# A change to a kernel

A Trainium2 kernel in raw Bass. Each change is traced through the code before it is run; then its result is given, and at the end why.

## The inputs

The reference program's inputs, by name, type and shape:

~~~text
L0_attn_x: float32 [4, 1024, 128]
L0_attn_Wq: float32 [128, 128]
L0_attn_bq: float32 [128]
L0_attn_Wk: float32 [128, 128]
L0_attn_bk: float32 [128]
L0_attn_Wv: float32 [128, 128]
L0_attn_bv: float32 [128]
L0_attn_Wo: float32 [128, 128]
L0_attn_bo: float32 [128]
L0_attn_rel_key: float32 [256, 8]
L0_ffn_w1_w: float32 [512, 128]
L0_ffn_w1_s: float32 [512]
L0_ffn_w2_w: float32 [512, 128]
L0_ffn_w2_s: float32 [512]
L0_ffn_h1_w: float32 [512, 512]
L0_ffn_h1_s: float32 [512]
L0_ffn_h2_w: float32 [512, 512]
L0_ffn_h2_s: float32 [512]
L0_ffn_w3_w: float32 [128, 512]
L0_ffn_w3_s: float32 [128]
~~~

## The kernel

This version passes the check below. Parts that the changes do not touch are left out, as marked.

~~~python
import concourse.bass as bass
from concourse import mybir
from contextlib import ExitStack
F32 = mybir.dt.float32
F32R = mybir.dt.float32r
BF16 = mybir.dt.bfloat16
ALU = mybir.AluOpType
ACT = mybir.ActivationFunctionType
AX = mybir.AxisListType
B, S, E = 4, 1024, 128
HD, H = 8, 16
P = 256
HID = 512
TOK = B * S
BLK = 128
NB = S // BLK
HG = 4
UNITS = B * H // HG
PARTS = 3
ROWS = PARTS * PARTS * HD
KROWS = 96
EPS = 1e-5
SCALE = float(HD) ** -0.5
# ... lines 24 to 29 stand in the diff
    [(2, 2, 2, 0), (3, 3, 2, 2)],
    [(6, 6, 1, 0), (7, 7, 1, 1), (2, 6, 1, 2), (3, 7, 1, 3)],
    [(4, 4, 2, 0), (5, 5, 2, 2)],
    [(0, 5, 2, 0), (0, 3, 1, 2), (4, 7, 1, 3)],
# ... lines 34 to 42 left out
MOVED = {1: 0, 2: 2, 4: 4, NG - 1: 0}
FAR = [2 * i for i in range(8)]
NEAR = [2 * i + 3 for i in range(8)]
EVENW, ODDW = 16, 7
EVENB = 8 * EVENW + 2
TCOLS = 4 * BLK
SLOTS = 3
SCOLS = 2 * TCOLS
PBUFS = 4
UH = 2 * HG
NU = B * H // UH
HPS = HG // 2
# ... lines 55 to 57 left out
QB = UH * NB
RCH = SCOLS // QB
FILL = BLK // RCH
MCH = 2
MASKS = FILL // MCH
BG = H // HG
DROW = B * H * S
FC = 512
NC = S // FC
NT = FC // 128
NZ = 4
# ... lines 69 to 77 stand in the diff
    return isinstance(u, int) and u == 0
def ap(handle, offset, dims):
    return bass.AP(handle, offset, dims)
def wait_alone(eng, sem, value, passed):
    eng.wait_ge(sem, value)
    eng.sem_inc(passed, 1)
# ... lines 84 to 87 left out
def statistics(nc, dve, st, mv, rs, src, chain, at, alone):
# ... lines 89 to 91 left out
    wait_alone(dve, chain, at, alone)
# ... lines 93 to 95 left out
    dve.wait_ge(chain, at + 1)
    nc.vector.tensor_scalar(rs[:, :], mv[:, :, 1], EPS, None, ALU.add).then_inc(chain, 1)
def normalised(nc, dve, ffn, n, which, src):
    at = n * PRE + 6 + 5 * which
    dve.wait_ge(ffn.r_sd, n * 2 + which + 1)
    nc.vector.reciprocal(ffn.rs[:, :], ffn.rs[:, :]).then_inc(ffn.r_dv, 1)
    dve.wait_ge(ffn.r_dv, at)
    for t in range(NB):
        last = nc.vector.tensor_scalar(ffn.y[:, t, :], src[:, t, :], ffn.mv[:, t, 0:1], ffn.rs[:, t:t + 1],
                                       ALU.subtract, ALU.mult)
    last.then_inc(ffn.r_dv, 1)
def attention_ffn(nc, x, Wq, bq, Wk, bk, Wv, bv, Wo, bo, rel, w1, s1, w2, s2, h1, sh1, h2, sh2, w3, s3, out):
    with ExitStack() as ctx:
        ctx.enter_context(nc.allow_non_contiguous_dma(reason="small parameters"))
        build(nc, ctx, x, Wq, bq, Wk, bk, Wv, bv, Wo, bo, rel, w1, s1, w2, s2, h1, sh1, h2, sh2, w3, s3, out)
def build(nc, ctx, x, Wq, bq, Wk, bk, Wv, bv, Wo, bo, rel, w1, s1, w2, s2, h1, sh1, h2, sh2, w3, s3, out):
    def sb(name, shape, dt=F32, where=ctx):
        return where.enter_context(nc.sbuf_tensor(name, shape, dt))
    def ps(name, shape, where=ctx):
        return where.enter_context(nc.psum_tensor(name, shape, F32))
    def sem(name):
        return ctx.enter_context(nc.semaphore(name))
    q_dram = nc.dram_tensor("q_dram", [PARTS, HD, B * H, S], BF16, kind="Internal")
    qr_dram = nc.dram_tensor("qr_dram", [PARTS, HD, B * H, S], BF16, kind="Internal")
    k_dram = nc.dram_tensor("k_dram", [HD, PARTS, B * H, S], BF16, kind="Internal")
# ... lines 121 to 124 left out
    ident = sb("ident", [128, 128])
# ... lines 126 to 129 left out
    s1_c, s2_c, sh1_c, sh2_c = (sb(n, [128, HC]) for n in ("s1_c", "s2_c", "sh1_c", "sh2_c"))
    s3_c = sb("s3_c", [128, 1])
    WEIGHTS = [("w1", w1, HC, E), ("w2", w2, HC, E), ("h1", h1, HC, HID), ("h2", h2, HC, HID), ("w3", w3, 1, HID)]
    a_small = sem("a_small")
    a_wl = [sem(f"a_wl{n}") for n in range(len(WEIGHTS))]
    def load_weight(n):
        nc.sync.dma_start(ffn.nat[n][:, :, :], WEIGHTS[n][1].rearrange("(r p) c -> p r c", p=128)).then_inc(a_wl[n], 16)
    flags = sb("flags", [1, 2], mybir.dt.int32)
    operands = ExitStack()
    q_sb = [sb(f"q_sb{p}", [KROWS, HG * S], BF16, operands) for p in range(2)]
    ffn = First()
    ffn.loaded = a_wl
    rows = ExitStack()
    ffn.y = sb("y", [128, NB, 128], F32, rows)
    ffn.oT = sb("oT", [128, S], F32, rows)
    ffn.x1T_hi = sb("x1T_hi", [128, S], F32R, rows)
    ffn.x1_first = sb("x1_first", [128, NB, 128], F32, rows)
    rows.close()
    sb("y_room", [128, NB, 128], F32, rows)
    ffn.x1T_lo = sb("x1T_lo", [128, S], F32R, rows)
    rows.close()
    q_rows = sb("q_rows", [ROWS, UH * S], BF16, operands)
    k_sb = [sb(f"k_sb{p}", [KROWS, HG * S], BF16, operands) for p in range(2)]
    v_sb = [sb(f"v_sb{p}", [128, NB, HG * 32], F32, operands) for p in range(2)]
    even = ExitStack()
    even_b = sb("even_b", [128, EVENB * BLK], F32, even)
    even.close()
    one = ExitStack()
    wq_sb, wk_sb, wv_sb = (sb(n, [128, 128], F32, one) for n in ("wq_sb", "wk_sb", "wv_sb"))
    rel_n = sb("rel_n", [128, P // 128, HD], F32, one)
    pads = sb("pads", [128, 2, 512], BF16, one)
    rel_s = sb("rel_s", [HD, P], F32, one)
    rel_r = sb("rel_r", [HD, P], F32, one)
    rel_p = sb("rel_p", [HD, PARTS, P], BF16, one)
    x_all = sb("x_all", [128, TOK], F32, one)
    xh = sb("xh", [128, NB, 128], F32, one)
    stats = sb("stats", [128, NB, 6], F32, one)
# ... lines 167 to 180 stand in the diff
    hmask = sb("hmask", [128, 2 * GAP], F32, one)
    hneg = sb("hneg", [128, 2 * GAP], F32, one)
    k_ext = sb("k_ext", [128, 2], F32, one)
    k_sel = sb("k_sel", [128, 2, 2 * GAP], F32, one)
    gap_max = sb("gap_max", [128, B], F32, one)
    gap_one = sb("gap_one", [128, 1], F32, one)
# ... lines 187 to 192 stand in the diff
    q_turned = sb("q_turned", [128, PARTS, S], BF16, one)
# ... lines 194 to 200 stand in the diff
    s_gtr = sem("s_gtr")
    s_gs = sem("s_gs")
    s_gst = sem("s_gst")
    s_gld = sem("s_gld")
# ... lines 205 to 221 left out
    s_rst = sem("s_rst")
# ... lines 223 to 229 left out
    s_vst = sem("s_vst")
    s_every = sem("s_every")
    s_wabs, s_wany = sem("s_wabs"), sem("s_wany")
    s_qst, s_kst, s_mst = sem("s_qst"), sem("s_kst"), sem("s_mst")
# ... lines 234 to 242 left out
    sp = nc.sync
    def load_rows(u, half):
        width = S // 2
        for copy in range(PARTS):
            to = ap(q_rows, copy * (UH * S) + half * width, [[PARTS * UH * S, PARTS * HD], [S, UH], [1, width]])
            sp.dma_start(to, ap(qr_dram, u * (UH * S) + half * width,
                                [[DROW, PARTS * HD], [S, UH], [1, width]])).then_inc(t_qr[half], 16)
    def load_q(u, hg):
# ... lines 251 to 256 stand in the diff
        own = PARTS * HD
        for copy in range(PARTS):
            sp.dma_start(k_sb[hg][copy * own:(copy + 1) * own, :],
                         ap(k_dram, (u * 2 + hg) * (HG * S), [[DROW, own], [1, HG * S]])).then_inc(t_k[hg], 16)
    def turned_view(to, part):
        return to[:, part, :].rearrange("p (r i) -> p r i", i=NB)
    def untouched_view(got, part):
        return got[:, part, :].rearrange("p (i r) -> p r i", i=NB)
    def sync_one(sp):
        def tokens(b):
            sp.dma_start(x_all[:, b * S:(b + 1) * S].rearrange("p (t e) -> p t e", e=E),
                         ap(x.tensor, b * (S * E), [[E, 128], [128 * E, NB], [1, E]])).then_inc(s_xin, 16)
        tokens(0)
        sp.dma_start(rel_n[:, :, :], ap(rel.tensor, 0, [[HD, 128], [128 * HD, P // 128], [1, HD]])).then_inc(s_relt, 16)
        for dst, src in ((wq_sb[:, :], Wq), (wk_sb[:, :], Wk), (wv_sb[:, :], Wv)):
# ... lines 272 to 282 stand in the diff
        sp.wait_ge(s_gst, 32)
        sp.dma_start(g_ext[:, :], ap(gx_dram, 0, [[0, H], [3, HD], [1, 3]])).then_inc(s_gld, 16)
        sp.wait_ge(s_pool, 3)
        sp.dma_start(rel_w[0:ROWS, 0:P], ap(g_dram, 0, [[0, PARTS], [P, HD * PARTS], [1, P]])).then_inc(s_rw, 16)
        sp.dma_start(rel_w[0:ROWS, P:P + BLK],
                     ap(g_dram, 0, [[0, PARTS], [P, HD * PARTS], [1, BLK]])).then_inc(s_rw, 16)
# ... lines 289 to 292 left out
        for p in range(2):
            for rows, dst, which in ((ROWS + MPARTS, q_sb[p], 0), (ROWS, k_sb[p], 1)):
                n = KROWS - rows
                sp.dma_start(ap(dst, rows * (HG * S), [[HG * S, n], [512, HG * S // 512], [1, 512]]),
# ... lines 297 to 307 stand in the diff
        def store(b, to, rows, part, got, done):
            sp.dma_start(ap(to, rows[0] * part + b * (H * S), [[S, H], [rows[1], HD], [1, S]]),
                         got[:, part, :]).then_inc(done, 16)
        def turned(b, part):
            sp.wait_ge(s_turned, b * PARTS + part + 1)
            store(b, qr_dram, (HD * DROW, DROW), part, q_turned, s_rst)
# ... lines 314 to 325 stand in the diff
                store(b, k_dram, (DROW, PARTS * DROW), part, k_parts, s_kst)
                if not last:
                    turned(b, part)
        batches(batch)
        shift(B - 1)
        for part in range(PARTS):
            turned(B - 1, part)
        sp.wait_ge(s_qst, 16 * PARTS * B)
        sp.wait_ge(s_rst, 16 * PARTS * B)
        sp.wait_ge(s_kst, 16 * PARTS * B)
        sp.wait_ge(s_mst, 16 * B)
        sp.wait_ge(s_gap, B + 3)
    def gpsimd_one(pool):
# ... lines 339 to 341 left out
        step(nc.gpsimd.memset(ident[:, :], 0.0), 1)
        step(nc.gpsimd.affine_select(out=ident[:, :], in_=ident[:, :], compare_op=ALU.not_equal, fill=1.0,
                                     base=0, pattern=[[-1, 128]], channel_multiplier=1), 2)
        step(nc.gpsimd.memset(rel_w[64:KROWS, :], 0.0), 3)
        step(nc.gpsimd.memset(hmask[:, :], 1.0), 4)
        step(nc.gpsimd.affine_select(out=hmask[:, :], in_=hmask[:, :], compare_op=ALU.is_ge, fill=0.0,
                                     base=0, pattern=[[0, 2], [-HD, GAP]], channel_multiplier=1), 5)
        step(nc.gpsimd.affine_select(out=hmask[:, :], in_=hmask[:, :], compare_op=ALU.is_ge, fill=0.0,
                                     base=HD - 1, pattern=[[0, 2], [HD, GAP]], channel_multiplier=-1), 6)
        step(nc.gpsimd.memset(hneg[:, :], 0.0), 7)
        step(nc.gpsimd.memset(gap_one[:, :], 0.0), 8)
        nc.gpsimd.memset(pads[:, 0, :], 0.0)
        step(nc.gpsimd.memset(pads[:, 1, :], 1.0), 9)
        for p in range(2):
# ... lines 356 to 361 stand in the diff
                if b > 0 and part == 0:
                    pool.wait_ge(s_rst, 16 * PARTS * b)
                nc.gpsimd.tensor_copy(turned_view(q_turned, part), untouched_view(q_parts, part)).then_inc(s_turned, 1)
            if b == 1:
# ... lines 366 to 372 stand in the diff
        def layernorm(b, first, meanwhile=None):
            tile = lambda t: x_all[:, b * S + t * E:b * S + (t + 1) * E] if isinstance(b, int) \
                else x_all[:, bass.ds(b * S + t * E, E)]
            dve.wait_ge(s_xin, b * 16 + 16)
# ... lines 377 to 384 left out
            nc.vector.tensor_scalar(var_e[:, :], mv[:, :, 1], EPS, None, ALU.add).then_inc(s_ln, 1)
# ... lines 386 to 390 left out
            nc.vector.scalar_tensor_tensor(out=nmr[:, :], in0=mv[:, :, 0], scalar=-1.0, in1=rstd[:, :],
                                           op0=ALU.mult, op1=ALU.mult).then_inc(s_ln, 1)
            dve.wait_ge(s_ln, b * LNS + 5)
            if not first:
                dve.wait_ge(s_tr, b * 2)
            for t in range(NB):
                last = nc.vector.tensor_scalar(xh[:, t, :], tile(t), rstd[:, t:t + 1], nmr[:, t:t + 1],
                                               ALU.mult, ALU.add)
            last.then_inc(s_xh, 1)
        def gap(b):
            dve.wait_ge(s_u, b * 2 + 2)
            nc.vector.tensor_reduce(out=gap_max[GAP:GAP + H, bass.ds(b, 1)], in_=p_tr[GAP:GAP + H, :], op=ALU.max,
                                    axis=AX.X).then_inc(s_gap, 1)
        def shift_rest(b):
            dve.wait_ge(s_mneg, b * 2 + 2)
# ... lines 406 to 416 stand in the diff
        def low_k(b):
            dve.wait_ge(s_mid, b * 2 + 2)
            nc.vector.tensor_tensor(k_parts[:, 2, :], k_rest[:, :], k_parts[:, 1, :], ALU.subtract).then_inc(s_low, 1)
        def batch(b, first, last_batch):
            if not last_batch:
                layernorm(b + 1, False, None if first else lambda: gap(b - 1))
            else:
                gap(b - 1)
            if not first:
# ... lines 426 to 430 left out
            if first:
                dve.wait_ge(s_gld, 16)
            nc.vector.tensor_tensor(k_ext[:, :], k_ext[:, :], g_ext[:, 0:2], ALU.add).then_inc(s_kx, 1)
# ... lines 434 to 436 left out
            if not first:
                dve.wait_ge(s_u, b * 2)
            for e in range(2):
                last = nc.vector.tensor_scalar(k_sel[:, e, :], hmask[:, :], k_ext[:, e:e + 1], None, ALU.mult)
            last.then_inc(s_sel, 1)
            dve.wait_ge(s_qf, b + 1)
            nc.vector.scalar_tensor_tensor(out=own[:, :], in0=kf[:, :], scalar=g_ext[:, 2:3], in1=qf[:, :],
                                           op0=ALU.add, op1=ALU.mult).then_inc(s_own, 1)
# ... lines 445 to 455 left out
        rel_t = p_v[0:HD, 0:P]
# ... lines 457 to 464 left out
        dve.wait_ge(s_gs, 5)
        nc.vector.tensor_tensor(rel_r[:, :], rel_s[:, :], rel_p[:, 0, :], ALU.subtract).then_inc(s_gs, 1)
        dve.wait_ge(s_gs, 6)
        nc.vector.tensor_copy(rel_p[:, 1, :], rel_r[:, :]).then_inc(s_gs, 1)
# ... lines 469 to 475 stand in the diff
        batches(batch)
        dve.wait_ge(s_wabs, CHECKS)
        nc.vector.tensor_scalar(low_max[:, :], low_max[:, :], 0.0, None, ALU.is_gt).then_inc(s_wany, 1)
        gap(B - 1)
# ... lines 480 to 482 left out
        nc.vector.tensor_reduce(out=gap_one[GAP:GAP + H, :], in_=gap_max[GAP:GAP + H, :], op=ALU.max,
# ... lines 484 to 486 left out
        shift_rest(B - 1)
        low_q(B - 1)
        dve.wait_ge(s_gsum, 1)
# ... lines 490 to 495 stand in the diff
                dve.wait_ge(s_low, B * 2 - 1)
            nc.vector.tensor_copy(turned_view(q_turned, part), untouched_view(q_parts, part)).then_inc(s_turned, 1)
        dve.wait_ge(s_gap, B + 3)
        dve.wait_ge(s_low, B * 2)
    def scalar_one(act):
# ... lines 501 to 503 left out
        def transposed(b, first):
            if not first:
# ... lines 506 to 508 left out
                nc.scalar.activation(xT[:, j * 512:(j + 1) * 512], p_tr[:, j * 512:(j + 1) * 512],
                                     ACT.Identity).then_inc(s_xT, 1)
        def low_bits(i):
# ... lines 512 to 519 stand in the diff
        def batch(b, first, last_batch):
            if not first and not last_batch:
                root(b + 1)
            act.wait_ge(s_q, b + 1)
            if not first:
                act.wait_ge(s_rest, b * 2)
                act.wait_ge(s_u, b * 2)
            nc.scalar.activation(qf[:, :], p_q[:, :], ACT.Identity, bias=bq_c[:, 0:1]).then_inc(s_qf, 1)
            act.wait_ge(s_k, b + 1)
# ... lines 529 to 534 stand in the diff
            nc.scalar.activation(q_pos[:, :], qf[:, :], ACT.Relu).then_inc(s_pos, 1)
            if last_batch:
                for c in range(FIRST_BEFORE):
                    copy_act(act, "even", c)
            if not first:
                act.wait_ge(s_turned, b * PARTS)
                act.wait_ge(s_qst, b * (16 * PARTS))
                act.wait_ge(s_kst, b * (16 * PARTS))
            nc.scalar.activation(q_parts[:, 0, :], qf[:, :], ACT.Identity).then_inc(s_hi, 1)
            act.wait_ge(s_kf, b + 1)
            nc.scalar.activation(k_parts[:, 0, :], kf[:, :], ACT.Identity).then_inc(s_hi, 1)
            act.wait_ge(s_rest, b * 2 + 1)
# ... lines 547 to 567 stand in the diff
        act.wait_ge(s_vst, B)
    def tensor_one(pe):
        pe.wait_ge(s_pool, 2)
        def transposes(b, first):
# ... lines 572 to 574 left out
            elif not first:
# ... lines 576 to 578 left out
            for t in range(NB):
                last = nc.tensor.transpose(p_tr[:, t * 128:(t + 1) * 128], xh[:, t, :], ident[:, :])
                if t % 4 == 3:
                    last.then_inc(s_tr, 1)
        def project_qk(b, first):
            pe.wait_ge(s_xT, b * 2 + 2)
            for bank, w, done, left in ((p_q, wq_sb, s_q, s_qf), (p_k, wk_sb, s_k, s_kf)):
                if not first:
# ... lines 587 to 590 left out
                last.then_inc(done, 1)
        def project_v(b, first):
            if not first:
                pe.wait_ge(s_vst, b)
# ... lines 595 to 598 left out
        def bound(b):
# ... lines 600 to 602 left out
            for j in range(2):
                c = slice(j * 512, (j + 1) * 512)
# ... lines 605 to 607 left out
        def batch(b, first, last_batch):
# ... lines 609 to 638 left out
        nc.tensor.matmul(p_tr[0:1, 128:256], low_any[:, :], ident[:, :], start=True, stop=True).then_inc(s_gsum, 1)
# ... lines 640 to 642 left out
        pe.wait_ge(s_vst, B)
    pone.close()
    one.close()
    t_cd = sem("t_cd")
    t_ca = sem("t_ca")
    sync_far, gpsimd_far, tensor_far, vector_far = \
        largest_scores(nc, sem, ident, rel_w, flags, q_sb, q_dram, k_dram, m_dram, r_dram, [(t_ca, FILL)])
    two = ExitStack()
    even = ExitStack()
# ... lines 652 to 667 left out
    t_alone = sem("t_alone")
# ... lines 669 to 672 left out
    t_rel = sem("t_rel")
    t_far = sem("t_far")
    t_near = sem("t_near")
# ... lines 676 to 700 left out
    PARTS_OF = {3: [(0, 0, 1), (1, 0, 1)], 4: [(2, 0, 2)], 5: [(2, 2, 2)]}
# ... lines 702 to 711 left out
        hg, k = divmod(k, per)
# ... lines 713 to 717 left out
    def set_of(m):
        g, hg, _ = step(m * HPS)
        return g, hg
    def entries(u):
        got = []
        for k in range(STEPS):
            got.append(("scores", u * STEPS + k))
            if k in ODD_AT:
                got.append(("odd", u * FILL + ODD_AT[k]))
            if k in EVEN_AT and u < NU - 1:
                got.append(("even", (u + 1) * FILL + EVEN_AT[k]))
            if ffn_at(u, k) is not None:
                got.append(("ffn", ffn_at(u, k)))
# ... lines 731 to 736 stand in the diff
        SLOT_OF[entry] = 1 + at % 2
        BEFORE[entry] = opening[at - 2] if at >= 2 else None
    order = [e for u in range(NU) for e in entries(u)]
    for at, entry in enumerate(order):
        SLOT_OF[entry] = at % SLOTS
# ... lines 742 to 748 stand in the diff
    for at, (kind, c) in enumerate(fills):
        CA[kind, c] = sum(by_act(*e) for e in fills[:at + 1])
        CD[kind, c] = at + 1 - CA[kind, c]
    REL = {e: at + 1 for at, e in enumerate(fills)}
    def freed(eng, entry):
        before = BEFORE[entry]
# ... lines 755 to 770 left out
        else:
            eng.wait_ge(t_cd, CD[before])
    def room_free(eng, m):
        if m >= 2:
            eng.wait_ge(s_turned, PARTS * B)
            eng.wait_ge(s_qst, 16 * PARTS * B)
            eng.wait_ge(s_kst, 16 * PARTS * B)
        if m == 3:
            eng.wait_ge(s_mst, 16 * B)
    def filled(eng, entry):
        eng.wait_ge(t_cd, CD[entry])
        eng.wait_ge(t_ca, CA[entry])
    def fill_views(kind, c, slot):
        r = (c % FILL) * RCH
        got = p_s[slot][:, :].rearrange("p (r h i) -> p h i r", h=UH, i=NB)
        if kind == "odd":
            to = odd_b[:, :].rearrange("p (h i r) -> p h i r", h=UH, i=ODDW)
            return to[:, :, :, r:r + RCH], got[:, :, 1:, :]
        got = p_s[slot][:, :].rearrange("p (r q) -> p q r", q=QB)
        return ap(even_b, NEAR[0] * BLK + r, [[EVENB * BLK, 128], [2 * BLK, QB], [1, RCH]]), got
    def masks(pool, u, m):
        r = m * MCH * RCH
        filled(pool, ("even", u * FILL + (m + 1) * MCH - 1))
        blocks = [[EVENB * BLK, 128], [2 * BLK, QB], [1, MCH * RCH]]
        far, near = (ap(even_b, kind[0] * BLK + r, blocks) for kind in (FAR, NEAR))
# ... lines 796 to 802 stand in the diff
    def widen(pool, u, hg):
        if u > 0:
            pool.wait_ge(t_pv, u * SETS - (1 - hg) * (NG - EVEN))
        at = (u * 2 + hg) * (NB * 32)
        nc.gpsimd.tensor_copy(v_sb[hg][:, :, :].rearrange("p n (h d) -> p n h d", h=HG)[:, :, :, 0:HD],
                              vo_all[:, at:at + NB * 32].rearrange("p (n h d) -> p n h d", n=NB, h=HG)).then_inc(t_v, 1)
    def relative(pe, kind, c):
        entry = (kind, c)
        u = c // FILL
        if kind == "even" and c % (FILL // 2) == 0:
            half = (c % FILL) // (FILL // 2)
            if u == 0 or half == 0:
                pe.wait_ge(t_qr[0], 16 + u * (PARTS * 16))
            else:
                pe.wait_ge(t_qr[1], u * (PARTS * 16))
        freed(pe, entry)
        slot = p_s[SLOT_OF[entry]]
        q = q_rows[:, :].rearrange("k (h r i) -> k r h i", h=UH, i=NB)
        for x in range(RCH):
            r = (c % FILL) * RCH + x
            w0 = BLK - 1 - r if kind == "odd" else P - 1 - r
            last = nc.tensor.matmul(slot[:, x * QB:(x + 1) * QB], rel_w[0:ROWS, w0:w0 + BLK], q[:, r, :, :],
                                    start=True, stop=True)
        last.then_inc(t_rel, 1)
    def copy_act(act, kind, c):
        entry = (kind, c)
        u = c // FILL
# ... lines 830 to 833 left out
        act.wait_ge(t_rel, REL[entry])
        to, got = fill_views(kind, c, SLOT_OF[entry])
        nc.scalar.activation(to, got, ACT.Copy).then_inc(t_ca, 1)
    def sync_two(sp):
        for dst, src in [(wo_sb[:, :], Wo), (bo_b[:, :], ap(bo.tensor, 0, [[0, 128], [1, 128]])),
                         (s3_c[:, :], s3.rearrange("(p a) -> p a", a=1))] + \
                [(d[:, :], ap(v.tensor, 0, [[1, 128], [128, HC]]))
                 for d, v in ((s1_c, s1), (s2_c, s2), (sh1_c, sh1), (sh2_c, sh2))]:
            sp.dma_start(dst, src).then_inc(a_small, 16)
        for u in range(1, NU):
            for half in range(2):
                sp.wait_ge(t_rel, REL["odd", (u - 1) * FILL + (half + 1) * (FILL // 2) - 1])
                load_rows(u, half)
            for hg in range(2):
# ... lines 848 to 853 stand in the diff
        for w in range(4):
            load_weight(w)
        sp.wait_ge(ffn.w, 1)
        load_weight(4)
    def gpsimd_two(pool):
        for u in range(1, NU):
            for m in range(MASKS):
# ... lines 861 to 863 left out
        pool.wait_ge(t_rel, REL["odd", NU * FILL - 1])
        pool.wait_ge(t_o, B)
        nc.gpsimd.tensor_copy(ffn.y[:, :, :].rearrange("p n (g d) -> p n g d", g=BG),
                              vo_all[:, 0:NB * 128].rearrange("p (g n d) -> p n g d", g=BG, n=NB)).then_inc(ffn.r_oc, 1)
        pool.wait_ge(ffn.r_dv, 7)
        pool.wait_ge(ffn.r_x, 16)
        nc.gpsimd.tensor_tensor(ffn.x1_first[:, :, :], ffn.x1_first[:, :, :], ffn.y[:, :, :], ALU.add).then_inc(ffn.r_x1, 1)
    def tensor_two(pe):
        def scores(u, k):
            g, hg, hp = step(k)
            entry = ("scores", u * STEPS + k)
            if k in (0, EVEN * HPS):
                pe.wait_ge(t_k[hg], (u + 1) * (PARTS * 16))
                pe.wait_ge(t_q[hg], (u + 1) * 32)
            freed(pe, entry)
            slot = p_s[SLOT_OF[entry]]
            for x in range(2):
                h = hp * 2 + x
                for j, i, n, col in PIECES[g]:
                    c = x * TCOLS + col * BLK
                    at = h * S + i * BLK
                    last = nc.tensor.matmul(slot[:, c:c + n * BLK],
                                            k_sb[hg][:, h * S + j * BLK:h * S + (j + 1) * BLK],
                                            ap(q_sb[hg], at, [[HG * S, KROWS], [2 * BLK, n], [1, BLK]]),
                                            start=True, stop=True)
            last.then_inc(t_s, 1)
        def values(u, m):
# ... lines 891 to 905 left out
            for j, i, blocks, col in PIECES[g]:
                at = (i % 2) * TCOLS + (i // 2) * BLK
# ... lines 908 to 914 left out
        def outputs(u, hg):
            pe.wait_ge(t_acc, u * 2 + hg + 1)
            for n in range(NB):
                at = (n % 2) * TCOLS + (n // 2) * BLK
# ... lines 919 to 925 left out
        def prepare(i):
# ... lines 927 to 941 left out
            elif i == HIDDEN:
                pe.wait_ge(ffn.r_dv, PRE)
                for t in range(NB):
                    last = nc.tensor.transpose(slot[:, t * 128:(t + 1) * 128], ffn.y[:, t, :], ident[:, :])
                last.then_inc(ffn.r_xtr, NC)
            else:
                c = 0
                for w, k0, nk in PARTS_OF[i]:
                    pe.wait_ge(a_wl[w], 16)
                    for k in range(k0, k0 + nk):
                        for r in range(WEIGHTS[w][2]):
                            last = nc.tensor.transpose(slot[:, c:c + 128], ffn.nat[w][:, r, k * 128:(k + 1) * 128],
                                                       ident[:, :])
                            c += 128
                last.then_inc(ffn.w, 1)
        for u in range(NU):
            for k in range(STEPS):
                scores(u, k)
                if k in ODD_AT:
                    relative(pe, "odd", u * FILL + ODD_AT[k])
                if k in EVEN_AT and u < NU - 1:
                    relative(pe, "even", (u + 1) * FILL + EVEN_AT[k])
# ... lines 964 to 972 left out
    def vector_two(dve):
        def even_term(h, pos, dims):
            return ap(even_b, (h * EVENW + pos) * BLK, [[EVENB * BLK, 128], [EVENW * BLK, 2]] + dims)
# ... lines 976 to 979 left out
        def add(u, k):
            g, hg, hp = step(k)
            h = hg * HG + hp * 2
            n = u * STEPS + k
            slot = SLOT_OF["scores", n]
# ... lines 985 to 991 stand in the diff
            if g in MOVED:
                m = n // HPS
                if hp == 0 and m < PBUFS:
                    room_free(dve, m)
# ... lines 996 to 999 left out
                last = nc.vector.tensor_tensor(probs[m % PBUFS][:, hp * 2:hp * 2 + 2, :], columns(slot, 0, run), term,
                                               ALU.add)
            elif g < EVEN:
                run = [[2 * BLK, 2], [1, BLK]]
                cols = columns(slot, 0, [[BLK, 2], [1, BLK]])
                last = nc.vector.tensor_tensor(cols, cols, even_term(h, NEAR[6], run), ALU.add)
            else:
                run = [[1, 3 * BLK]]
                cols = columns(slot, 0, run)
                last = nc.vector.tensor_tensor(cols, cols, odd_term(h, 4, run), ALU.add)
            last.then_inc(t_add, 1)
        def copy_fill(kind, c):
            entry = (kind, c)
            u = c // FILL
# ... lines 1014 to 1017 left out
            dve.wait_ge(t_rel, REL[entry])
            to, got = fill_views(kind, c, SLOT_OF[entry])
            nc.vector.tensor_copy(to, got).then_inc(t_cd, 1)
        def sum_up(u, hg):
            dve.wait_ge(t_pv, u * SETS + (2 * EVEN + (hg + 1) * (NG - EVEN)))
            nc.vector.tensor_tensor(o_acc[:, hg, BLK:S], o_acc[:, hg, BLK:S], p_o[:, BLK:S],
                                    ALU.add).then_inc(t_acc, 1)
        def normalise(u, hg):
            done = u * 2 + hg + 1
            dve.wait_ge(t_otr, done)
            o_t = p_o[:, :].rearrange("p (q d) -> p q d", d=32)
            nc.vector.reciprocal(o_rcp[:, :], o_t[:, :, HD]).then_inc(t_rcp, 1)
            dve.wait_ge(t_rcp, done)
            dst = vo_all[:, (done - 1) * (HG * NB * HD):done * (HG * NB * HD)]
            nc.vector.tensor_tensor(dst.rearrange("p (q d) -> p q d", d=HD), o_t[:, :, 0:HD],
                                    o_rcp[:, :].unsqueeze(2).broadcast_to([128, HG * NB, HD]),
                                    ALU.mult).then_inc(t_o, 1)
# ... lines 1035 to 1039 left out
        def split(i):
# ... lines 1041 to 1046 left out
            c, at = 0, made(i) - len(PARTS_OF[i])
            for w, k0, nk in PARTS_OF[i]:
                n = nk * WEIGHTS[w][2] * 128
                at += 1
                dve.wait_ge(ffn.hi, at)
# ... lines 1052 to 1055 left out
        def first_y():
            dve.wait_ge(ffn.r_y, NC)
            slot = p_s[SLOT_OF["ffn", PROJECT]]
            nc.vector.tensor_tensor(ffn.y[:, :, :], slot[:, :].rearrange("p (t e) -> p t e", e=E),
                                    bo_b[:, :].unsqueeze(1).broadcast_to([128, NB, 128]), ALU.add).then_inc(ffn.r_dv, NC)
# ... lines 1061 to 1069 left out
        def first(k):
# ... lines 1071 to 1089 left out
    def scalar_two(act):
        def exps(u, k):
# ... lines 1092 to 1102 left out
            got = to if step(k)[0] in MOVED else p_s[SLOT_OF["scores", n]][:, :]
            nc.scalar.activation(to, got, ACT.Exp, scale=SCALE).then_inc(t_exp, 1)
        def keep(u, hg):
            if u == 0 and hg == 0:
                act.wait_ge(s_rst, 16 * PARTS * B)
# ... lines 1108 to 1150 left out
    sync_three, gpsimd_three, tensor_three, scalar_three, vector_three = \
        stage3(nc, sb, ps, sem, ident, vo_all, x, out, WEIGHTS, ffn, flags, wo_sb, bo_b, s1_c, s2_c, sh1_c, sh2_c, s3_c)
    with nc.Block() as block:
        @block.sync
        def _(sp):
# ... lines 1156 to 1160 left out
        def _(pool):
# ... lines 1162 to 1166 left out
        def _(pe):
# ... lines 1168 to 1172 left out
        def _(dve):
# ... lines 1174 to 1178 left out
        def _(act):
# ... lines 1180 to 1182 left out
def largest_scores(nc, sem, ident, rel_w, flags, q_sb, q_dram, k_dram, m_dram, r_dram, chunks_copied):
    W = 4 * BLK
    got = ExitStack()
    got.enter_context(nc.sbuf_tensor("chunks_room", [128, EVENB * BLK], F32))
# ... lines 1187 to 1211 left out
    def sync_far(sp):
        def head(g, first):
            if not first:
                sp.wait_ge(e_part, g * EPARTS)
            sp.dma_start(q_h[:, :], ap(q_dram, g * S, [[DROW, PARTS * HD], [0, PARTS], [1, S]])).then_inc(e_load, 16)
            sp.dma_start(k_h[:, :], ap(k_dram, g * S, [[0, PARTS], [DROW, PARTS * HD], [1, S]])).then_inc(e_load, 16)
# ... lines 1218 to 1223 left out
        with sp.If(taken(sp)):
# ... lines 1225 to 1227 left out
            for hg in range(2):
                sp.dma_start(q_sb[hg][ROWS:ROWS + MPARTS, :],
                             ap(m_dram, hg * (HG * S), [[DROW, MPARTS], [1, HG * S]])).then_inc(e_back, 16)
            sp.wait_ge(e_back, 32)
    def gpsimd_far(pool):
        def head(g, first):
            wait_alone(pool, e_skew, g * 32 + 32, e_alone)
            nc.gpsimd.affine_select(out=skewed[:, :, :], in_=skewed[:, :, :], compare_op=ALU.is_ge, fill=MASKED,
                                    base=2 * BLK, pattern=[[0, NB], [-1, 3 * BLK]], channel_multiplier=1).then_inc(e_mask, 1)
        with pool.If(taken(pool)):
            turns(pool, HEADS, head)
    def tensor_far(pe):
        def head(g, first):
# ... lines 1241 to 1257 left out
            nc.tensor.transpose(p_w[0][0:NB, 0, 0:BLK], neg_max[:, :], ident[:, :]).then_inc(e_tr, 1)
# ... lines 1259 to 1263 left out
    def vector_far(dve):
        def head(g, first):
# ... lines 1266 to 1272 left out
            for i in range(NB):
                step = g * (2 * NB) + i * 2
                tile = p_w[i % 4][:, :, :].rearrange("p t w -> p (t w)")
                near = min(3, i + 1)
                end = (i + 1) * BLK
                dve.wait_ge(e_score, g * NB + i + 1)
                nc.vector.tensor_tensor(tile[:, end - near * BLK:end], tile[:, end - near * BLK:end],
                                        skewed[:, i, (3 - near) * BLK:3 * BLK], ALU.add).then_inc(e_max, 1)
# ... lines 1281 to 1299 left out
def stage3(nc, sb, ps, sem, ident, vo_all, x, out, WEIGHTS, ffn, flags, wo_sb, bo_b, s1_c, s2_c, sh1_c, sh2_c, s3_c):
# ... lines 1301 to 1332 left out
    def layers(n):
        got = [(n, 1, 0), (n, 1, 1), (n, 2, 0), (n, 2, 1)]
# ... lines 1335 to 1340 left out
    Z = {t: i + 1 for i, t in enumerate(TILES)}
    SILU, GATE = (0, 0), (0, 1)
    HID = ((1, False), (2, False))
# ... lines 1344 to 1351 left out
    def bank_free(eng, tile):
        at = Z[tile] - 1 - NZ
        if at < 0:
            return
        before = TILES[at]
        if before in GHI:
            eng.wait_ge(f_ghi, GHI[before])
        elif before in OUTS:
            eng.wait_ge(w_zT, OUTS[before])
        elif before in GATED:
# ... lines 1362 to 1374 left out
    def later(g):
        w, k = LATER[g]
        cols = slice(k, k + 1) if w == 3 else slice(0, HC)
        return ([whi, wlo][x][w][:, cols, :].rearrange("p k c -> p (k c)") for x in range(2))
    def sync_three(sp):
        def tokens(n):
            sp.dma_start(x1_rows(n), ap(x.tensor, n * (S * E), [[E, 128], [128 * E, NB], [1, E]])).then_inc(r_x, 16)
# ... lines 1382 to 1394 left out
    def gpsimd_three(pool):
        def gather(n):
            pool.wait_ge(r_otr, n * NC)
            nc.gpsimd.tensor_copy(o_cur[:, :, :].rearrange("p n (g d) -> p n g d", g=BG), heads_of(n)).then_inc(ffn.r_oc, 1)
        def add_x(n):
            pool.wait_ge(r_dv, n * PRE + 7)
            pool.wait_ge(r_x, n * 16 + 16)
            nc.gpsimd.tensor_tensor(x1_rows(n), x1_rows(n), y[:, :, :], ALU.add).then_inc(r_x1, 1)
        def add_x1(n):
            pool.wait_ge(w_dv, n * POST + POST)
            nc.gpsimd.tensor_tensor(res[n % 2][:, :, :], res[n % 2][:, :, :], x1_rows(n), ALU.add).then_inc(w_sum, 1)
        def split(n, k):
            for o in range(HC):
                at = gate(n, k, o)
                pool.wait_ge(f_mul, at)
# ... lines 1410 to 1412 left out
                pool.wait_ge(f_hi, at)
# ... lines 1414 to 1428 left out
    def tensor_three(pe):
# ... lines 1430 to 1433 left out
        def weight(g):
# ... lines 1435 to 1438 left out
            for t in range(NT):
                got = ffn.nat[w][:, t, k * 128:(k + 1) * 128] if w == 3 else ffn.nat[w][:, 0, t * 128:(t + 1) * 128]
# ... lines 1441 to 1467 left out
        def layer(n, l, k, low_parts):
# ... lines 1469 to 1471 left out
            else:
                if l == 1:
                    pe.wait_ge(f_lo0, gate(n, k, HC - 1))
                else:
                    pe.wait_ge(f_lo, hid(n, l - 1, k, HC - 1))
                hi, lo = ([t[k][(l + 1) % 2][:, j, :] for j in range(HC)] for t in (hid_hi, hid_lo))
            for tile in layer_tiles(n, l, k):
# ... lines 1479 to 1481 left out
                cols = slice(o * 128, (o + 1) * 128)
# ... lines 1483 to 1533 left out
    def scalar_three(act):
# ... lines 1535 to 1546 left out
        def pre_hi(n):
            if n > 0:
                act.wait_ge(f_z, Z[n - 1, 0, 1, 1, HC - 1])
# ... lines 1550 to 1552 left out
        def weight_hi(g):
            act.wait_ge(ffn.w, EARLY + g + 1)
            hi, _ = later(g)
            nc.scalar.activation(hi, p_post[g % NC][:, :], ACT.Copy).then_inc(ffn.hi, 1)
        def silus(n, k):
            for tile in layer_tiles(n, 0, k):
# ... lines 1559 to 1564 left out
                nc.scalar.activation(act_f[k][:, o, :], bank(tile)[:, :], ACT.Silu,
                                     scale=s1_c[:, o:o + 1]).then_inc(f_act, 1)
                if n == 0 and o % 2 == 1:
                    weight_hi(2 * k + o // 2)
        def gelus(n, l, k):
            for tile in layer_tiles(n, l, k):
# ... lines 1571 to 1577 left out
                nc.scalar.activation(act_f[k][:, o, :], bank(tile)[:, :], ACT.Gelu, scale=sc).then_inc(f_act, 1)
                nc.scalar.activation(hid_hi[k][l % 2][:, o, :], bank(tile)[:, :], ACT.Gelu, scale=sc).then_inc(f_ghi, 1)
        def outputs(n, k):
# ... lines 1581 to 1584 left out
            nc.scalar.activation(zT[:, k * FC:(k + 1) * FC], bank(tile)[:, :], ACT.Copy,
                                 scale=s3_c[:, 0:1]).then_inc(w_zT, 1)
# ... lines 1587 to 1612 left out
    def vector_three(dve):
        def pre_y(n):
            if n > 0:
                dve.wait_ge(r_xtr, n * NC)
            for k in range(NC):
                dve.wait_ge(r_y, n * NC + k + 1)
                nc.vector.tensor_tensor(y[:, k * NT:(k + 1) * NT, :], p_pre[k][:, :].rearrange("p (t e) -> p t e", e=E),
                                        bo_b[:, :].unsqueeze(1).broadcast_to([128, NT, 128]), ALU.add).then_inc(r_dv, 1)
# ... lines 1621 to 1653 left out
        def gated(n, k):
            for o in range(HC):
# ... lines 1656 to 1658 left out
                nc.vector.scalar_tensor_tensor(out=act_f[k][:, o, :], in0=bank(tile)[:, :],
                                               scalar=s2_c[:, o:o + 1], in1=act_f[k][:, o, :],
                                               op0=ALU.mult, op1=ALU.mult).then_inc(f_mul, 1)
# ... lines 1662 to 1696 left out
        nc.vector.tensor_tensor(res[(B - 1) % 2][:, :, :], res[(B - 1) % 2][:, :, :], x1_rows(B - 1), ALU.add).then_inc(w_last, 1)
# ... lines 1698 to 1716 left out
~~~

## The check

Each version is built for the chip and then run in the instruction-level simulator with its race detector on. The run must end, and the outputs must be finite and agree with the reference within bounds. A version can fail by a data race, a semaphore race, a deadlock, NaN or inf, wrong values, a read of memory that it has not written, or a refusal by the build. The simulator fills memory that was never written with NaN and refuses most reads of bytes that still belong to an earlier tile.

## Change 1, to the kernel above

~~~diff
--- before.py
+++ after.py
@@ -24,6 +24,7 @@
 LIMIT = 60.0 / SCALE
 GAP = 32
 MASKED = -1.0e30
+UNCAPPED = 3.0e38
 PIECES = [
     [(0, 4, 2, 0), (1, 5, 2, 2)],
     [(0, 0, 2, 0), (1, 1, 2, 2)],
@@ -69,9 +70,10 @@
 HC = HID // 128
 PRE, POST = 12, 5
 MPARTS = 2
-EVEN_REST = 912
-STORED_ROOM = 4360
+EVEN_REST = 144
+STORED_ROOM = 5184
 FIRST_BEFORE = 4
+FIRST_ACT = 6
 class First:
     pass
 def is_first(u):
@@ -167,14 +169,15 @@
     mv = sb("mv", [128, NB, 2], F32, one)
     var_e, std, rstd, nmr = (sb(n, [128, NB], F32, one) for n in ("var_e", "std", "rstd", "nmr"))
     xT = sb("xT", [128, S], F32, one)
-    CHECKS = 3
+    CHECKS = 2
+    CHECKED = (HC * E * 2 + HC * HID * 2 + HID) // CHECKS
     every = sb("every", [128, HC * E * 2 + HC * HID * 2 + HID], F32, one)
-    low_part = sb("low_part", [128, HC * HID], F32, one)
+    low_part = sb("low_part", [128, CHECKED], F32, one)
     sb("even_rest", [128, EVEN_REST], F32, one)
     qf, kf, q_rest, k_rest = (sb(n, [128, S], F32, one) for n in ("qf", "kf", "q_rest", "k_rest"))
     q_pos = sb("q_pos", [128, S], F32, one)
     own = sb("own", [128, S], F32, one)
-    bv_b = sb("bv_b", [128, NB, 128], F32, one)
+    bv_b = sb("bv_b", [128, 128], F32, one)
     bq_c, bk_c, r0_c, kb_c = (sb(n, [128, 1], F32, one) for n in ("bq_c", "bk_c", "r0_c", "kb_c"))
     gx = sb("gx", [HD, 3], F32, one)
     g_ext = sb("g_ext", [128, 3], F32, one)
@@ -187,6 +190,8 @@
     gap_any = sb("gap_any", [128, 1], F32, one)
     low_max = sb("low_max", [128, CHECKS], F32, one)
     low_any = sb("low_any", [128, 1], F32, one)
+    exp_warm = sb("exp_warm", [128, 1], F32, one)
+    far_keep, near_cap = (sb(n, [128, MCH * RCH], F32, one) for n in ("far_keep", "near_cap"))
     sb("stored_room", [128, STORED_ROOM], F32, one)
     q_parts, k_parts = (sb(n, [128, PARTS, S], BF16, one) for n in ("q_parts", "k_parts"))
     m_parts = sb("m_parts", [H, MPARTS, S], BF16, one)
@@ -194,7 +199,8 @@
     pone = ExitStack()
     p_tr, p_q, p_k, p_v = (ps(n, [128, S], pone) for n in ("p_tr", "p_q", "p_k", "p_v"))
     s_alone = sem("s_alone")
-    s_par = sem("s_par")
+    s_par, s_bv = sem("s_par"), sem("s_bv")
+    s_last = sem("s_last")
     s_wts = sem("s_wts")
     s_relt = sem("s_relt")
     s_pads = sem("s_pads")
@@ -251,6 +257,8 @@
         at = (u * 2 + hg) * (HG * S)
         sp.dma_start(q_sb[hg][0:ROWS, :], ap(q_dram, at,
                      [[DROW, PARTS * HD], [0, PARTS], [1, HG * S]])).then_inc(t_q[hg], 16)
+    def load_m(u, hg):
+        at = (u * 2 + hg) * (HG * S)
         sp.dma_start(q_sb[hg][ROWS:ROWS + MPARTS, :], ap(m_dram, at,
                      [[DROW, MPARTS], [1, HG * S]])).then_inc(t_q[hg], 16)
     def load_k(u, hg):
@@ -272,11 +280,11 @@
             sp.dma_start(dst, src).then_inc(s_wts, 16)
         for dst, src in ((bq_c[:, :], bq.rearrange("(p a) -> p a", a=1)),
                          (bk_c[:, :], bk.rearrange("(p a) -> p a", a=1)),
-                         (r0_c[:, :], ap(rel.tensor, 0, [[0, H], [1, HD], [1, 1]])),
-                         (bv_b[:, :, :], ap(bv.tensor, 0, [[0, 128], [0, NB], [1, 128]]))):
+                         (r0_c[:, :], ap(rel.tensor, 0, [[0, H], [1, HD], [1, 1]]))):
             sp.dma_start(dst, src).then_inc(s_par, 16)
         sp.wait_ge(s_xin, 16)
         tokens(1)
+        sp.dma_start(bv_b[:, :], ap(bv.tensor, 0, [[0, 128], [1, 128]])).then_inc(s_bv, 16)
         sp.wait_ge(s_gs, 9)
         sp.dma_start(g_dram.ap(), rel_p[:, :, :]).then_inc(s_gst, 16)
         sp.dma_start(gx_dram.ap(), gx[:, :]).then_inc(s_gst, 16)
@@ -297,11 +305,6 @@
                              ap(pads, which * 512, [[2 * 512, n], [0, HG * S // 512], [1, 512]])).then_inc(s_pads, 16)
         sp.wait_ge(s_pads, 16 * 4)
         sp.wait_ge(s_rw, 32)
-        c = 0
-        for _, w, rows, cols in WEIGHTS:
-            sp.dma_start(every[:, c:c + rows * cols].rearrange("p (r c) -> p r c", r=rows),
-                         w.rearrange("(r p) c -> p r c", p=128)).then_inc(s_every, 16)
-            c += rows * cols
         def shift(b):
             sp.wait_ge(s_mr, b + 1)
             sp.dma_start(ap(m_dram, b * (H * S), [[S, H], [DROW, MPARTS], [1, S]]), m_parts[:, :, :]).then_inc(s_mst, 16)
@@ -314,12 +317,22 @@
         def batch(b, first, last):
             if b == 2:
                 sp.wait_ge(s_mst, 16)
+                for hg in range(2):
+                    load_m(0, hg)
+            if not first:
+                shift(b - 1)
+            if b == 1:
+                for done in (s_qst, s_kst, s_rst):
+                    sp.wait_ge(done, 16 * PARTS)
                 sp.dma_start(q_rows[:, :], ap(qr_dram, 0, [[DROW, PARTS * HD], [0, PARTS], [1, UH * S]])).then_inc(t_qr[0], 16)
                 for hg in range(2):
                     load_k(0, hg)
                     load_q(0, hg)
-            if not first:
-                shift(b - 1)
+                c = 0
+                for _, w, rows, cols in WEIGHTS:
+                    sp.dma_start(every[:, c:c + rows * cols].rearrange("p (r c) -> p r c", r=rows),
+                                 w.rearrange("(r p) c -> p r c", p=128)).then_inc(s_every, 16)
+                    c += rows * cols
             for part, made in enumerate((s_hi, s_mid, s_low)):
                 sp.wait_ge(made, b * 2 + 2)
                 store(b, q_dram, (HD * DROW, DROW), part, q_parts, s_qst)
@@ -356,6 +369,14 @@
             pad = v_sb[p][:, :, :].rearrange("p n (h d) -> p n h d", h=HG)
             step(nc.gpsimd.memset(pad[:, :, :, HD:32], 0.0), 10 + 2 * p)
             step(nc.gpsimd.memset(pad[:, :, :, HD:HD + 1], 1.0), 11 + 2 * p)
+        r = FIRST_ACT * RCH
+        nc.gpsimd.memset(far_keep[:, :], 1.0).then_inc(s_last, 1)
+        nc.gpsimd.memset(near_cap[:, :], UNCAPPED).then_inc(s_last, 1)
+        pool.wait_ge(s_last, 2)
+        nc.gpsimd.affine_select(out=far_keep[:, :], in_=far_keep[:, :], compare_op=ALU.is_ge, fill=0.0, base=-1 - r,
+                                pattern=[[-1, MCH * RCH]], channel_multiplier=1).then_inc(s_last, 1)
+        nc.gpsimd.affine_select(out=near_cap[:, :], in_=near_cap[:, :], compare_op=ALU.is_ge, fill=MASKED, base=r,
+                                pattern=[[1, MCH * RCH]], channel_multiplier=-1).then_inc(s_last, 1)
         for b in range(B - 1):
             for part, made in enumerate((s_hi, s_mid, s_low)):
                 pool.wait_ge(made, b * 2 + 1)
@@ -366,7 +387,7 @@
                 pool.wait_ge(s_vst, 1)
                 for hg in range(2):
                     widen(pool, 0, hg)
-        for m in range(MASKS):
+        for m in range(FIRST_ACT // MCH):
             masks(pool, 0, m)
         pool.wait_ge(s_gap, B + 3)
     def vector_one(dve):
@@ -406,11 +427,14 @@
             nc.vector.scalar_tensor_tensor(out=m_parts[:, 1, :], in0=p_tr[0:H, :], scalar=-1.0, in1=m_parts[:, 0, :],
                                            op0=ALU.mult, op1=ALU.subtract).then_inc(s_mr, 1)
         def biased_v(b):
+            if b == 0:
+                dve.wait_ge(s_bv, 16)
             dve.wait_ge(s_v, b + 1)
             to = vo_all[:, b * (NB * 128):(b + 1) * (NB * 128)]
             nc.vector.tensor_tensor(to.rearrange("p (g n x) -> p g n x", g=BG, n=NB),
                                     p_v[:, :].rearrange("p (n g x) -> p g n x", n=NB, g=BG),
-                                    bv_b[:, :, :].rearrange("p n (g x) -> p g n x", g=BG), ALU.add).then_inc(s_vst, 1)
+                                    bv_b[:, :].rearrange("p (g x) -> p g x", g=BG).unsqueeze(2).broadcast_to([128, BG, NB, 128 // BG]),
+                                    ALU.add).then_inc(s_vst, 1)
         def low_q(b):
             dve.wait_ge(s_mid, b * 2 + 1)
             nc.vector.tensor_tensor(q_parts[:, 2, :], q_rest[:, :], q_parts[:, 1, :], ALU.subtract).then_inc(s_low, 1)
@@ -469,7 +493,7 @@
         dve.wait_ge(s_gs, 7)
         nc.vector.tensor_tensor(rel_p[:, 2, :], rel_r[:, :], rel_p[:, 1, :], ALU.subtract).then_inc(s_gs, 1)
         nc.vector.tensor_copy(gx[:, 2:3], rel_s[:, P - 1:P]).then_inc(s_gs, 1)
-        dve.wait_ge(s_par, 4 * 16)
+        dve.wait_ge(s_par, 3 * 16)
         nc.vector.tensor_tensor(kb_c[:, :], bk_c[:, :], r0_c[:, :], ALU.add).then_inc(s_gs, 1)
         dve.wait_ge(s_pool, 8)
         nc.vector.tensor_scalar(hneg[:, GAP:GAP + H], hmask[:, GAP:GAP + H], -1.0, None, ALU.mult).then_inc(s_gs, 1)
@@ -490,6 +514,17 @@
         nc.vector.tensor_reduce(out=flags[:, :], in_=p_tr[0:1, 0:256].rearrange("p (f c) -> p f c", f=2), op=ALU.max,
                                 axis=AX.X).then_inc(s_gap, 1)
         low_k(B - 1)
+        dve.wait_ge(s_last, 4)
+        for c in range(FIRST_ACT, FILL):
+            dve.wait_ge(t_rel, REL["even", c])
+            near, got = fill_views("even", c, SLOT_OF["even", c])
+            far = ap(even_b, FAR[0] * BLK + c * RCH, [[EVENB * BLK, 128], [2 * BLK, QB], [1, RCH]])
+            kept = slice((c - FIRST_ACT) * RCH, (c - FIRST_ACT + 1) * RCH)
+            keep, cap = (t[:, kept].unsqueeze(1).broadcast_to([128, QB, RCH]) for t in (far_keep, near_cap))
+            nc.vector.tensor_tensor(far, got, keep, ALU.mult).then_inc(s_last, 1)
+            nc.vector.tensor_tensor(near, got, cap, ALU.min).then_inc(t_cd, 1)
+        dve.wait_ge(t_cd, FILL - FIRST_ACT)
+        dve.wait_ge(s_last, 4 + FILL - FIRST_ACT)
         dve.wait_ge(s_rst, 16 * PARTS * (B - 1))
         for part in range(PARTS):
             if part == 2:
@@ -512,8 +547,7 @@
             act.wait_ge(s_every, 16 * len(WEIGHTS))
             if i > 0:
                 act.wait_ge(s_wabs, i)
-            n = every.shape[1]
-            c = slice(i * (HC * HID), min((i + 1) * (HC * HID), n))
+            c = slice(i * CHECKED, (i + 1) * CHECKED)
             low = every[:, c].bitcast(mybir.dt.uint16).rearrange("p (c two) -> p c two", two=2)[:, :, 0]
             nc.scalar.activation(low_part[:, 0:c.stop - c.start], low, ACT.Copy,
                                  accum_out=low_max[:, i:i + 1]).then_inc(s_wabs, 1)
@@ -529,6 +563,8 @@
             nc.scalar.activation(kf[:, :], p_k[:, :], ACT.Identity, bias=kb_c[:, 0:1]).then_inc(s_kf, 1)
             if first:
                 root(1)
+            if b == 2:
+                low_bits(0)
             if not last_batch:
                 transposed(b + 1, False)
             act.wait_ge(s_qf, b + 1)
@@ -547,21 +583,21 @@
             nc.scalar.activation(q_parts[:, 1, :], q_rest[:, :], ACT.Identity).then_inc(s_mid, 1)
             act.wait_ge(s_rest, b * 2 + 2)
             nc.scalar.activation(k_parts[:, 1, :], k_rest[:, :], ACT.Identity).then_inc(s_mid, 1)
+            if b == 2:
+                low_bits(1)
             if not first:
                 act.wait_ge(s_mst, b * 16)
             for j in range(2):
                 act.wait_ge(s_u, b * 2 + j + 1)
                 nc.scalar.activation(m_parts[:, 0, j * 512:(j + 1) * 512], p_tr[0:H, j * 512:(j + 1) * 512],
                                      ACT.Identity, scale=-1.0).then_inc(s_mneg, 1)
-            if first:
-                for i in range(CHECKS):
-                    low_bits(i)
             if last_batch:
-                for c in range(FIRST_BEFORE, FILL):
+                for c in range(FIRST_BEFORE, FIRST_ACT):
                     copy_act(act, "even", c)
+                nc.scalar.activation(exp_warm[:, :], ident[:, 0:1], ACT.Exp, scale=0.0)
         root(0)
         transposed(0, True)
-        act.wait_ge(s_par, 4 * 16)
+        act.wait_ge(s_par, 3 * 16)
         act.wait_ge(s_gs, 10)
         batches(batch)
         act.wait_ge(s_low, B * 2)
@@ -731,6 +767,7 @@
         if u == NU - 1:
             got += [("ffn", FFN_AT[k]) for k in range(STEPS, LATEST + 1) if k in FFN_AT]
         return got
+    FIRST_DVE = (FILL - FIRST_ACT) // MCH
     SLOT_OF, BEFORE = {}, {}
     opening = [("even", c) for c in range(FILL)]
     for at, entry in enumerate(opening):
@@ -742,7 +779,7 @@
         BEFORE[entry] = order[at - SLOTS] if at >= SLOTS else (None, opening[-2], opening[-1])[at]
     def by_act(kind, c):
         if (kind, c) in opening:
-            return True
+            return c < FIRST_ACT
         return c % FILL in (ACT_ODD if kind == "odd" else ACT_EVEN).values()
     fills = opening + [e for e in order if e[0] in ("odd", "even")]
     CD, CA = {}, {}
@@ -796,7 +833,7 @@
         nc.gpsimd.affine_select(out=far, in_=near, compare_op=ALU.is_ge, fill=0.0, base=-1 - r,
                                 pattern=[[0, QB], [-1, MCH * RCH]],
                                 channel_multiplier=1).then_inc(t_far, 1)
-        wait_alone(pool, t_far, u * MASKS + m + 1, t_alone)
+        wait_alone(pool, t_far, u * MASKS + m + 1 - (0 if u == 0 else FIRST_DVE), t_alone)
         nc.gpsimd.affine_select(out=near, in_=near, compare_op=ALU.is_ge, fill=MASKED, base=r,
                                 pattern=[[0, QB], [1, MCH * RCH]],
                                 channel_multiplier=-1).then_inc(t_near, 1)
@@ -848,6 +885,7 @@
                 sp.wait_ge(t_s, u * STEPS - (1 - hg) * (NG - EVEN) * HPS)
                 load_k(u, hg)
                 load_q(u, hg)
+                load_m(u, hg)
         sp.wait_ge(t_rel, REL["odd", NU * FILL - 1])
         sp.dma_start(ffn.x1_first[:, :, :], ap(x.tensor, 0, [[E, 128], [128 * E, NB], [1, E]])).then_inc(ffn.r_x, 16)
         sp.wait_ge(t_add, added((NU - 1) * STEPS + ESTEPS))
@@ -985,7 +1023,7 @@
             if not BIASED[g]:
                 return
             if k == HPS:
-                dve.wait_ge(t_near, (u + 1) * MASKS)
+                dve.wait_ge(t_near, (u + 1) * MASKS - FIRST_DVE)
             if k == ESTEPS + 2 * HPS:
                 filled(dve, ("odd", u * FILL + FILL - 1))
             dve.wait_ge(t_s, n + 1)
~~~

### Trace

1. The hunks, in order.
- Constants: `UNCAPPED`, `EVEN_REST` 912 to 144, `STORED_ROOM` 4360 to 5184, `FIRST_ACT = 6`.
- Tensors: `CHECKS` 3 to 2, `low_part` [128, CHECKED], `bv_b` [128, 128]; new `exp_warm`, `far_keep`, `near_cap`.
- Semaphores: `s_bv`, `s_last`.
- `load_m` split from `load_q`.
- `sync_one`: `bv_b` load moved to `s_bv`; `every` loads moved into batch 1; first q/k loads moved from batch 2 to 1, m loads kept at 2.
- Pool: builds the two mask tiles; masks only m = 0..2 for u = 0.
- Vector: broadcast bias, `s_par` 48, copies of even chunks 6 and 7.
- Scalar: `low_bits` in batch 2, copies 4 and 5 only, an Exp into `exp_warm`.
- Bookkeeping: `FIRST_DVE`, `by_act`, `t_far` and `t_near` counts, `load_m` in `sync_two`.

2. Layout, in floats per partition. `even_b` is 130*128 = 16640. From `wq_sb` through `every` the sum is 384+16+512+256+256+384+4096+1024+48+16+32+1024+5632 = 13680. Old: 13680+2048+912 = 16640. New: 5632/2 = 2816, and 13680+2816+144 = 16640. The room holds. Below it, `bv_b` loses 896; `far_keep` and `near_cap` add 64. With 32-byte slots `exp_warm` adds 8 and `low_max` stays 8, a net of -824, which is the +824 given to `stored_room`. `q_parts` therefore keeps its address under that padding.

3. Does the batch-1 load read DRAM too early? At b = 1 sync waits `s_qst`, `s_kst` and `s_rst` for 16*3 = 48, exactly the stores issued in batch 0 (`turned(0, part)` included). Unit 0 needs heads 0..7, all batch 0. The store of batch 1 comes afterwards, so only batch 0 can meet those counts. For m, `shift(0)` is issued at b = 1, and b = 2 waits `s_mst` 16 before `load_m` and before `shift(1)`. `t_q[hg]` still totals 32 per unit, matching `(u + 1) * 32`. The waits need only batch-0 work, so no cycle forms.

4. `every` and `low_bits`. Sync issues five loads at b = 1; Scalar waits `s_every` 80 at b = 2. Slices are 0..2816 and 2816..5632, and `s_wabs` ends at 2 = `CHECKS`. Could even copy 0 overwrite `low_part` early? In batch 3 Scalar waits `s_qf`, b+1 = 4, raised by its own later instruction; the ScalarE queue is strict FIFO by the Trainium skill's PSUM page, and the copies follow that wait. Closed for `every` as well.

5. Bias. `s_par` now has three loads and both printed waits ask 48. `s_bv` gets one load, waited for at b = 0. The view [128, 4, 8, 32] with a zero step over n supplies `bv_b[g*32+x]` for every n. The values are the same as before; one input is PSUM and the other SBUF, which is legal.

6. Mask tiles. r = 6*16 = 96, as in `masks` with m = 3 (3*2*16). Pool's two memsets raise `s_last` to 2, it waits 2, and the selects raise it to 4. Vector waits 4 and later adds two; its final wait is 4+8-6 = 6. No other increment can meet these. The direct `pool.wait_ge` is not `wait_alone`; the first select in `masks` also follows plain waits, through `filled`, so nothing printed makes this illegal.

7. The Vector fill. c = 6 uses slot 1 and c = 7 slot 2, with mask columns 0..15 and 16..31. `far = got*keep` gives got or 0; `near = min(got, cap)` gives got or -1e30, and 3e38 is finite in fp32. FAR blocks are 0, 2, ..., 126 and NEAR blocks 3, 5, ..., 129, so they do not meet; Pool's part is columns 0..95 and this part 96..127. Each instruction has one PSUM input, within the PSUM page's limit. The far read precedes the near read on Vector and `t_cd` follows near, so PE's reuse through `freed` is released after both.

8. Counts. `CA` for even 5 is 6; `CD` for even 6 and 7 are 1 and 2. The first reuses of slots 1 and 2 have `BEFORE` even 6 and even 7. `t_far` gets 3 at u = 0; at u = 1, m = 0 the wait is 4+0+1-1 = 4, right. At u = 3, m = 3: 12+4-1 = 15, right. `t_near` at u = 0 is 4-1 = 3, and Vector itself waited for `t_cd` 2 and `s_last` 6 before stage two, covering its own fills.

9. Can the Vector fill deadlock? It follows the flags and `low_k(B - 1)`. PE's even 6 and 7 need Scalar's copies 4 and 5, which do not wait on these Vector fills. PE's exact place for the two is left out, but either side of `s_gsum` leaves no cycle in the printed waits.

10. Do any readers still expect eight Scalar copies? `largest_scores(..., [(t_ca, FILL)])` is not altered. After the opening `t_ca` is now 6, and the missing two counts arrive only from stage-two copies, which need PE. A wait for `t_ca` 8 before stage two would hang. The lines that use `chunks_copied` are left out. The printed far bodies sit under `If(taken(...))`, so such a wait is expected to run only when scores pass `LIMIT`, 60/SCALE. This is a real defect on the fallback path; whether the check's inputs take it is not shown.

11. Reuse of the new small tiles by stage two. `far_keep` and `near_cap` lie after `even_b`'s room and may be covered by a stage-two tensor. Vector's last read of them precedes `t_cd` 2, and the first PE entry in slot 2 waits for it. An entry in slot 1 waits only for 1, so an early odd copy there could be close; `ODD_AT`, the layout and the copy's guard are left out, so no race is established. `exp_warm` has no increment, but later Scalar exponentials follow it in FIFO order, and slot reuse passes through them. Its input `ident` is finite and long written.

12. Weighing. The riskiest new access is Vector's paired read of slots 1 and 2; it is closed by `.then_inc(t_cd, 1)` on the second read and by `freed`. The stale `(t_ca, FILL)` is the only fault found, and it hangs only if reached, most likely solely on the fallback path. On ordinary inputs the printed lines forecast a pass, with a hang as the main alternative.

Verdict before the run: it passes the check (chance of passing: 62 in 100).

### Result

The version passed the check.

## Why change 1 passed

A near version failed with a semaphore race:

~~~text
SemaphoreRace: DVE (I-10031) increments semaphore 180:t_far from 3 to 4 and is not ordered after Pool (I-469)'s wait for it >= 1, which can be met by Pool (I-467) (incremented it to 1) and also by this update: on hardware the wait may pass after either.
~~~

From that version to this one:

~~~diff
--- before.py
+++ after.py
@@ -522,7 +522,8 @@
             kept = slice((c - FIRST_ACT) * RCH, (c - FIRST_ACT + 1) * RCH)
             keep, cap = (t[:, kept].unsqueeze(1).broadcast_to([128, QB, RCH]) for t in (far_keep, near_cap))
-            nc.vector.tensor_tensor(far, got, keep, ALU.mult).then_inc((t_far, t_near)[c - FIRST_ACT], 1)
+            nc.vector.tensor_tensor(far, got, keep, ALU.mult).then_inc(s_last, 1)
             nc.vector.tensor_tensor(near, got, cap, ALU.min).then_inc(t_cd, 1)
         dve.wait_ge(t_cd, FILL - FIRST_ACT)
+        dve.wait_ge(s_last, 4 + FILL - FIRST_ACT)
         dve.wait_ge(s_rst, 16 * PARTS * (B - 1))
         for part in range(PARTS):
@@ -767,4 +768,5 @@
             got += [("ffn", FFN_AT[k]) for k in range(STEPS, LATEST + 1) if k in FFN_AT]
         return got
+    FIRST_DVE = (FILL - FIRST_ACT) // MCH
     SLOT_OF, BEFORE = {}, {}
     opening = [("even", c) for c in range(FILL)]
@@ -832,5 +834,5 @@
                                 pattern=[[0, QB], [-1, MCH * RCH]],
                                 channel_multiplier=1).then_inc(t_far, 1)
-        wait_alone(pool, t_far, u * MASKS + m + 1, t_alone)
+        wait_alone(pool, t_far, u * MASKS + m + 1 - (0 if u == 0 else FIRST_DVE), t_alone)
         nc.gpsimd.affine_select(out=near, in_=near, compare_op=ALU.is_ge, fill=MASKED, base=r,
                                 pattern=[[0, QB], [1, MCH * RCH]],
@@ -1022,5 +1024,5 @@
                 return
             if k == HPS:
-                dve.wait_ge(t_near, (u + 1) * MASKS)
+                dve.wait_ge(t_near, (u + 1) * MASKS - FIRST_DVE)
             if k == ESTEPS + 2 * HPS:
                 filled(dve, ("odd", u * FILL + FILL - 1))
~~~

The place most exposed is the completion signal of Vector's new `far` writes.

In the near version chunk 6 raised `t_far` and chunk 7 raised `t_near`. Pool waits on `t_far` at 1 for m = 0, before its second select overwrites `near`, which the first select reads. Vector's `t_far` update follows only its own waits, among them `s_last` 4 and `t_rel`; none printed depends on that Pool wait. The message says so: DVE I-10031 takes `t_far` from 3 to 4 unordered with Pool I-469's wait for 1, which Pool I-467 or this update can meet. Rule: an increment that a wait did not count, but that can also meet it, must be ordered after that wait or after the increments that the wait counted; this update is ordered after neither.

The passing line is `.then_inc(s_last, 1)`. Pool's one wait on `s_last` asks 2. Vector adds only after `dve.wait_ge(s_last, 4)`, and the last two of those four come from selects placed after Pool's wait. Vector's increments are therefore ordered behind it. `t_far` and `t_near` now belong to Pool alone in the printed lines, giving 3 at u = 0, so the `t_near` wait, and the `t_far` wait from u = 1 on, subtract `FIRST_DVE` = (8 - 6) / 2 = 1. Vector covers its own two `far` writes with `s_last` 6 and its two `near` writes with `t_cd` 2.

On a chip. No chip run of this version is shown, and a pass in the simulator leaves that open.

The trace in hindsight. The forecast was right. Steps 6 and 8 decided it: `s_last` goes 2, 4, 6 with ordered increments, and `t_far` is 3 after u = 0, 4 at u = 1, m = 0, and 15 at u = 3, m = 3 (31 at the last, u = 7, m = 3).

Step 6 states the ordering without asking what would happen if Vector signalled on Pool's semaphore, which is the near failure.

Steps 9, 10 and 11 rested partly on left-out lines. The pass shows no hang or race from steps 9 and 11 in the run made. Step 10's `[(t_ca, FILL)]` still stands in the passing version, where the opening gives `t_ca` 6, not 8. Its use is left out, so the words "a real defect" in step 10 go beyond the printed lines; a hang on the fallback path is not run as far as shown.

To carry over. When part of one engine's work moves to another engine, check that the new engine's increments are ordered after each wait that the old engine still makes on the same semaphore without counting them, or after the increments that such a wait counts; if the signal moves to another semaphore, recount every later wait on the old one.
